# A change to a kernel

A Trainium2 kernel in Tile for eight cores. Each change is traced through the code before it is run; then its result is given, and at the end why.

## The inputs

The reference program's inputs, by name, type and shape, before any split over the cores:

~~~text
x: bfloat16 [16, 1024, 128]
adj: bfloat16 [16, 1024, 1024]
L0_gnn_W: bfloat16 [128, 256]
L0_gnn_b: bfloat16 [128]
L1_gnn_W: bfloat16 [128, 128]
L1_gnn_b: bfloat16 [128]
L2_gnn_We1: bfloat16 [2, 256, 128]
L2_gnn_be1: bfloat16 [2, 128]
L2_gnn_We2: bfloat16 [2, 128, 1]
L2_gnn_be2: bfloat16 [2, 1]
L2_gnn_Wu1: bfloat16 [2, 256, 256]
L2_gnn_bu1: bfloat16 [2, 256]
L2_gnn_Wu2: bfloat16 [2, 256, 128]
L2_gnn_bu2: bfloat16 [2, 128]
L2_gnn_gamma: bfloat16 [2, 128]
L2_gnn_beta: bfloat16 [2, 128]
L3_gnn_W: bfloat16 [128, 128]
L3_gnn_a: bfloat16 [256, 1]
~~~

## The kernel

This version passes the check below.

~~~python
from concourse import bass, mybir
F32 = mybir.dt.float32
BF16 = mybir.dt.bfloat16
F16 = mybir.dt.float16
ALU = mybir.AluOpType
ACT = mybir.ActivationFunctionType
AX = mybir.AxisListType
P = 128
N = 1024
KB = 8
D = 128
LAYERS = 2
OFF_TILE, OFF_NT = 112, 3
DIA_TILE, DIA_NT = 128, 4
NT = (KB - 1) * OFF_NT + DIA_NT
POS_BIAS = -1024.0
EPS = 1e-5
def input_shard_spec():
    full = ("core_a", "core_b", "hbm")
    return {"x": (full, None, None), "adj": (full, None, None)}
class Ctx:
    pass
def block_shape(i, j):
    if i == j:
        return DIA_TILE, DIA_NT
    return OFF_TILE, OFF_NT
def tile_base(i, j):
    return j * OFF_NT + (DIA_NT - OFF_NT if j > i else 0)
def setup_core(c, ins):
    nc = c.nc
    cp = c.const
    ones_f = c.work.tile([P, P], F32, name="ones_f", tag="zr", bufs=2)
    nc.gpsimd.memset(ones_f[:], 1.0)
    idf = c.work.tile([P, P], F32, name="idf", tag="zr", bufs=2)
    nc.gpsimd.affine_select(out=idf[:], in_=ones_f[:], pattern=[[-1, P]], compare_op=ALU.is_equal, fill=0.0, base=0, channel_multiplier=1)
    c.neg_half = cp.tile([P, KB], F32, name="neg_half")
    nc.gpsimd.memset(c.neg_half[:], -0.5)
    tri = c.work.tile([P, P], F32, name="tri", tag="gt", bufs=2)
    nc.gpsimd.affine_select(out=tri[:], in_=ones_f[:], pattern=[[1, P]], compare_op=ALU.is_ge, fill=0.0, base=0, channel_multiplier=-1)
    sub = c.work.tile([P, P], F32, name="sub", tag="gt", bufs=2)
    nc.gpsimd.affine_select(out=sub[:], in_=ones_f[:], pattern=[[-1, P]], compare_op=ALU.is_equal, fill=0.0, base=-1, channel_multiplier=1)
    it = c.work.tile([P, 512], mybir.dt.int32, name="it", tag="wh2")
    nc.gpsimd.iota(it[:], pattern=[[1, 512]], base=1, channel_multiplier=0)
    c.ident = cp.tile([P, P], BF16, name="ident")
    nc.vector.tensor_copy(c.ident[:], idf[:])
    c.ones_row = cp.tile([1, P], BF16, name="ones_row")
    nc.vector.memset(c.ones_row[:], 1.0)
    c.ones_col = cp.tile([P, 1], BF16, name="ones_col")
    nc.vector.memset(c.ones_col[:], 1.0)
    w0 = c.work.tile([P, 256], BF16, name="w0", tag="en")
    nc.scalar.dma_start(out=w0[:], in_=ins["L0_gnn_W"][:, :])
    c.b0 = cp.tile([1, P], BF16, name="b0")
    nc.scalar.dma_start(out=c.b0[:], in_=ins["L0_gnn_b"][:].rearrange("(o d) -> o d", o=1))
    w1 = c.work.tile([P, P], BF16, name="w1", tag="yn", bufs=2)
    nc.scalar.dma_start(out=w1[:], in_=ins["L1_gnn_W"][:, :])
    c.b1 = cp.tile([P, P], BF16, name="b1")
    nc.scalar.dma_start(out=c.b1[:], in_=ins["L1_gnn_b"][:].partition_broadcast(P))
    c.w0t = [transposed(c, w0[:, :P], "w0ta"), transposed(c, w0[:, P:], "w0tb")]
    c.w1t = transposed(c, w1[:], "w1t")
    c.tri_incl = cp.tile([P, P], BF16, name="tri_incl")
    nc.vector.tensor_copy(c.tri_incl[:], tri[:])
    c.tri_strict = cp.tile([P, P], BF16, name="tri_strict")
    nc.vector.tensor_tensor(c.tri_strict[:], tri[:], idf[:], op=ALU.subtract)
    c.iota_b = cp.tile([P, 512], F16, name="iota_b")
    nc.vector.tensor_scalar(c.iota_b[:], it[:], POS_BIAS, None, op0=ALU.add)
    c.bias_id = cp.tile([P, P], BF16, name="bias_id")
    nc.vector.tensor_scalar(c.bias_id[:], idf[:], POS_BIAS, None, op0=ALU.mult)
    c.dmat = cp.tile([P, P], BF16, name="dmat")
    nc.vector.tensor_tensor(c.dmat[:], idf[:], sub[:], op=ALU.subtract)
    c.ends = cp.tile([P, 2, KB, KB], F32, name="ends")
def transposed(c, src, name, tag=None):
    nc = c.nc
    ps = c.psum.tile([P, P], BF16, name="tp_ps", tag="m")
    nc.tensor.transpose(ps[:], src, c.ident[:])
    t = c.work.tile([P, P], BF16, name=name, tag=tag) if tag else c.const.tile([P, P], BF16, name=name)
    nc.vector.tensor_copy(t[:], ps[:])
    return t
def setup_rest(c, ins):
    nc = c.nc
    cp = c.const
    def load(ap, shape, name):
        t = cp.tile(shape, BF16, name=name)
        nc.scalar.dma_start(out=t[:], in_=ap)
        return t
    we1 = load(ins["L2_gnn_We1"].rearrange("l (h p) d -> p (l h) d", p=P), [P, 4, P], "we1")
    wu1 = load(ins["L2_gnn_Wu1"].rearrange("l (h p) d -> p (l h) d", p=P), [P, 4, 256], "wu1")
    wu2 = load(ins["L2_gnn_Wu2"].rearrange("l (h p) d -> p (l h) d", p=P), [P, 4, P], "wu2")
    be1 = load(ins["L2_gnn_be1"].rearrange("(o l) d -> o l d", o=1), [1, 2, P], "be1")
    bu2 = load(ins["L2_gnn_bu2"].rearrange("(o l) d -> o l d", o=1), [1, 2, P], "bu2")
    bu1b = load(ins["L2_gnn_bu1"].rearrange("l (h p) -> p (l h)", p=P), [P, 4], "bu1b")
    bu1 = cp.tile([P, 4], F32, name="bu1")
    nc.vector.tensor_copy(bu1[:], bu1b[:])
    we2 = load(ins["L2_gnn_We2"].rearrange("l p o -> p (l o)"), [P, 2], "we2")
    be2 = load(ins["L2_gnn_be2"].rearrange("l o -> (l o)").partition_broadcast(P), [P, 2], "be2")
    hbe2 = cp.tile([P, 2], F32, name="hbe2")
    nc.vector.tensor_scalar(hbe2[:], be2[:], 0.5, None, op0=ALU.mult)
    gamma = load(ins["L2_gnn_gamma"].rearrange("l d -> (l d)").partition_broadcast(P), [P, 256], "gamma")
    beta = load(ins["L2_gnn_beta"].rearrange("l d -> (l d)").partition_broadcast(P), [P, 256], "beta")
    ls = range(LAYERS)
    c.we1a = [we1[:, 2 * l, :] for l in ls]
    c.we1b = [we1[:, 2 * l + 1, :] for l in ls]
    c.wu1 = [[wu1[:, 2 * l + h, :] for h in range(2)] for l in ls]
    c.wu2 = [[wu2[:, 2 * l + h, :] for h in range(2)] for l in ls]
    c.be1 = [be1[:, l, :] for l in ls]
    c.bu2 = [bu2[:, l, :] for l in ls]
    c.bu1 = [[bu1[:, 2 * l + h:2 * l + h + 1] for h in range(2)] for l in ls]
    c.we2 = [we2[:, l:l + 1] for l in ls]
    c.hbe2 = [hbe2[:, l:l + 1] for l in ls]
    c.gamma = [gamma[:, l * P:(l + 1) * P] for l in ls]
    c.beta = [beta[:, l * P:(l + 1) * P] for l in ls]
    c.capm = cp.tile([P, KB, KB], F32, name="capm")
    nc.gpsimd.memset(c.capm[:], float(OFF_TILE * OFF_NT) + POS_BIAS)
    nc.gpsimd.memset(c.capm[:].rearrange("p a b -> p (a b)")[:, 0:KB * KB:KB + 1], float(DIA_TILE * DIA_NT) + POS_BIAS)
    c.w3x = cp.tile([P, P + 1], BF16, name="w3x")
    nc.scalar.dma_start(out=c.w3x[:, :P], in_=ins["L3_gnn_W"][:, :])
    av = cp.tile([P, 2], BF16, name="av")
    nc.scalar.dma_start(out=av[:], in_=ins["L3_gnn_a"][:, :].rearrange("(t p) o -> p (t o)", p=P))
    w3t = transposed(c, c.w3x[:, :P], "w3t", "pT")
    ps = c.psum.tile([P, 2], F32, name="wa_ps", tag="m")
    nc.tensor.matmul(ps[:], w3t[:], av[:], start=True, stop=True)
    nc.vector.tensor_copy(c.w3x[:, P:P + 1], ps[:, 0:1])
    c.wa2 = cp.tile([P, P], BF16, name="wa2")
    nc.vector.tensor_copy(c.wa2[:], ps[:, 1:2].to_broadcast([P, P]))
def ln_half(c, ys, name):
    nc = c.nc
    st = c.small.tile([P, 4, 6], F32, name=name + "_st", tag="bn_st")
    mv = c.small.tile([P, 4, 2], F32, name=name + "_mv", tag="bn_mv", bufs=3)
    for q, y in enumerate(ys):
        nc.vector.bn_stats(st[:, q, :], y)
        nc.vector.bn_aggr(mv[:, q, :], st[:, q, :])
    ve = c.small.tile([P, 4], F32, name=name + "_ve", tag="bn_ve")
    nc.vector.tensor_scalar(ve[:], mv[:, :, 1], EPS, None, op0=ALU.add)
    rstd = c.small.tile([P, 4], F32, name=name + "_rs", tag="bn_rs", bufs=3)
    nc.gpsimd.tensor_tensor(rstd[:], ve[:], c.neg_half[:, :4], op=ALU.pow)
    return mv, rstd
def ln_relu(c, x, pool, tag):
    nc = c.nc
    h = pool.tile([P, KB, D], BF16, name="h_" + tag, tag=tag)
    for hf in range(2):
        mv, rstd = ln_half(c, [x[:, 4 * hf + q, :] for q in range(4)], "ln")
        for q in range(4):
            nc.vector.tensor_scalar(h[:, 4 * hf + q, :], x[:, 4 * hf + q, :], mv[:, q, 0:1], rstd[:, q:q + 1], op0=ALU.subtract, op1=ALU.mult)
        sl = h[:, 4 * hf:4 * hf + 4, :]
        nc.vector.tensor_scalar(sl, sl, 0.0, None, op0=ALU.max)
    return h
def transpose_feat(c, h, name, tag):
    nc = c.nc
    t = c.work.tile([P, N], BF16, name=name, tag=tag)
    for hf in range(2):
        ps = c.psum.tile([P, 512], BF16, name="tf_ps", tag="m")
        for kk in range(4):
            nc.tensor.transpose(ps[:, kk * P:(kk + 1) * P], h[:, 4 * hf + kk, :], c.ident[:])
        nc.scalar.copy(t[:, hf * 512:(hf + 1) * 512], ps[:])
    return t
def load_strip(c, adj_b, k):
    t = c.work.tile([P, N], BF16, name="strip", tag="strip", bufs=2)
    c.nc.gpsimd.dma_start(out=t[:], in_=adj_b[k * P:(k + 1) * P, :])
    return t
def slot_view(big, i, j):
    st, nt = block_shape(i, j)
    tb = tile_base(i, j)
    return big[i][:, tb:tb + nt, :st]
def build_strip(c, b, adj_b, adjT, i, psum_tag):
    nc = c.nc
    mask = load_strip(c, adj_b, i)
    nc.vector.tensor_scalar(mask[:], mask[:], 0.0, None, op0=ALU.not_equal)
    maskT = c.work.tile([P, KB, P], BF16, name="maskT", tag="maskT")
    nc.vector.tensor_scalar(maskT[:], adjT[i][:], 0.0, None, op0=ALU.not_equal)
    cnt_ps = c.psum.tile([P, KB], F32, name="cnt_ps", tag="m")
    for j in range(KB):
        nc.tensor.matmul(cnt_ps[:, j:j + 1], maskT[:, j, :], c.ones_col[:], start=True, stop=True)
    cnt = c.small.tile([P, KB], BF16, name="cnt", tag="cnt")
    nc.vector.tensor_copy(cnt[:], cnt_ps[:])
    st_ps = c.psum.tile([P, KB], F32, name="st_ps", tag="m")
    nc.tensor.matmul(st_ps[:], c.tri_strict[:], cnt[:], start=True, stop=True)
    start = c.small.tile([P, KB], F32, name="start", tag="start")
    nc.vector.tensor_scalar(start[:], st_ps[:], POS_BIAS, None, op0=ALU.add)
    nc.vector.tensor_tensor(c.ends[:, b, i, :], start[:], cnt[:], op=ALU.add)
    posm = c.work.tile([P, KB, P], F16, name="posm", tag="posm")
    for h in range(2):
        pos_ps = c.psum.tile([P, 4, P], F32, name="pos_ps", tag="m")
        nc.tensor.matmul(pos_ps[:], c.bias_id[:], mask[:, h * 512:(h + 1) * 512], start=True, stop=False)
        nc.tensor.matmul(pos_ps[:], c.tri_strict[:], cnt[:, 4 * h:4 * h + 4].unsqueeze(2).to_broadcast([P, 4, P]), start=False, stop=False)
        for jj in range(4):
            nc.tensor.matmul(pos_ps[:, jj, :], maskT[:, 4 * h + jj, :], c.tri_incl[:], start=False, stop=(jj == 3))
        nc.scalar.copy(posm[:, 4 * h:4 * h + 4, :], pos_ps[:])
    for j in range(KB):
        st, nt = block_shape(i, j)
        cap = st * nt
        pn = slot_view(c.pn, i, j)
        pm = slot_view(c.pm, i, j)
        gt = c.work.tile([P, cap], BF16, name="gt", tag="gt", bufs=2)
        nc.vector.tensor_scalar(gt[:], c.iota_b[:, :cap], start[:, j:j + 1], None, op0=ALU.is_gt)
        pn_ps = c.psum.tile([P, nt, st], F32, name="pn_ps", tag="z", bufs=3)
        nc.tensor.matmul(pn_ps[:], c.dmat[:], gt[:].rearrange("p (t s) -> p t s", s=st), start=True, stop=True)
        nc.scalar.copy(pn, pn_ps[:])
        rt = c.psum.tile([P, nt, st], F32, name="rt", tag=psum_tag, bufs=3 if psum_tag == "z" else 2)
        nc.tensor.matmul(rt[:], posm[:, j, :], pn, start=True, stop=True)
        nc.vector.tensor_tensor(pm, rt[:], c.iota_b[:, :cap].rearrange("p (t s) -> p t s", s=st), op=ALU.is_equal)
def edge_messages(c, l, xb, ab, adjT, msgT, hook):
    nc = c.nc
    for i in range(KB):
        sc = c.sc[i % 4]
        for j in range(KB):
            st, nt = block_shape(i, j)
            tb = tile_base(i, j)
            z = c.psum.tile([P, nt, st], F32, name="z", tag="z", bufs=3)
            nc.tensor.matmul(z[:], ab[:, 0, i, :], slot_view(c.pn, i, j), start=True, stop=False)
            nc.tensor.matmul(z[:], ab[:, 1, j, :], slot_view(c.pm, i, j), start=False, stop=True)
            zr = c.work.tile([P, nt, st], BF16, name="zr", tag="zr", bufs=2)
            nc.scalar.activation(zr[:], z[:], ACT.Relu)
            for t in range(nt):
                nc.tensor.matmul(sc[:st, tb + t:tb + t + 1], zr[:, t, :], c.we2[l], start=True, stop=True)
        th = c.small.tile([P, NT], F32, name="th", tag="th")
        nc.scalar.activation(th[:], sc, ACT.Tanh, bias=c.hbe2[l], scale=0.5)
        w = c.small.tile([P, NT, 2], BF16, name="w", tag="w")
        nc.vector.tensor_scalar(w[:], th[:].unsqueeze(2).to_broadcast([P, NT, 2]), 0.5, 0.5, op0=ALU.mult, op1=ALU.add)
        ut = c.work.tile([P, KB, P], BF16, name="ut", tag="ut")
        for h in range(2):
            t0 = tile_base(i, 4 * h)
            t1 = tile_base(i, 4 * h + 4) if h == 0 else NT
            n = t1 - t0
            nT = c.ring.tile([P, 13, P], BF16, name="nT", tag="nT")
            mT = c.ring.tile([P, 13, P], BF16, name="mT", tag="mT")
            nc.sync.dma_start_transpose(out=mT[:, :n, :], in_=c.pm[i][:, t0:t1, :])
            nc.sync.dma_start_transpose(out=nT[:, :n, :], in_=c.pn[i][:, t0:t1, :])
            mv = mT[:, :n, :].rearrange("p t (a b) -> p t a b", b=2)
            nc.vector.tensor_tensor(mv, mv, w[:, t0:t1, :].unsqueeze(2).to_broadcast([P, n, P // 2, 2]), op=ALU.mult)
            u = c.psum.tile([P, 4, P], F32, name="u", tag="u")
            for jj in range(4):
                j = 4 * h + jj
                st, nt = block_shape(i, j)
                tb = tile_base(i, j) - t0
                for t in range(nt):
                    nc.tensor.matmul(u[:, jj, :], mT[:st, tb + t, :], nT[:st, tb + t, :], start=(t == 0), stop=(t == nt - 1))
            nc.vector.tensor_tensor(ut[:, 4 * h:4 * h + 4, :], u[:], adjT[i][:, 4 * h:4 * h + 4, :], op=ALU.mult)
        mp = c.psum.tile([P, P], F32, name="mp", tag="m")
        for j in range(KB):
            nc.tensor.matmul(mp[:], xb[:, j, :], ut[:, j, :], start=(j == 0), stop=(j == KB - 1))
        nc.scalar.copy(msgT[:, i * P:(i + 1) * P], mp[:])
        if hook:
            hook(l * KB + i)
def dense_messages(c, l, xb, xT, adjT, msgT):
    nc = c.nc
    abT = []
    for q, w in enumerate((c.we1a[l], c.we1b[l])):
        t = c.dn.tile([P, N], F32, name=f"abT{q}", tag=f"abT{q}")
        for h in range(2):
            sl = slice(h * 512, (h + 1) * 512)
            ps = c.psum.tile([P, 512], F32, name="abT_ps", tag="m")
            nc.tensor.matmul(ps[:], w[:], xT[:, sl], start=True, stop=(q == 1))
            if q == 0:
                nc.tensor.matmul(ps[:], c.be1[l], c.ones_wide[:], start=False, stop=True)
            nc.scalar.copy(t[:, sl], ps[:])
        abT.append(t)
    aT, bT = abT
    for i in range(KB):
        ut = c.work.tile([P, KB, P], BF16, name="ut", tag="ut")
        a_i = c.dn.tile([P, P], F32, name="a_i", tag="a_i")
        nc.vector.tensor_copy(a_i[:], aT[:, i * P:(i + 1) * P])
        with tc_loop(c, P) as n:
            r = c.dn.tile([P, N], BF16, name="r", tag="r")
            nc.scalar.activation(r[:], bT[:], ACT.Relu, bias=a_i[:, bass.ds(n, 1)], scale=1.0)
            s_ps = c.psum.tile([P, KB], F32, name="s_ps", tag="m")
            for j in range(KB):
                nc.tensor.matmul(s_ps[:, j:j + 1], r[:, j * P:(j + 1) * P], c.we2[l], start=True, stop=True)
            sg = c.dn.tile([P, KB], F32, name="sg", tag="sg")
            nc.scalar.activation(sg[:], s_ps[:], ACT.Tanh, bias=c.hbe2[l], scale=0.5)
            nc.vector.tensor_scalar(sg[:], sg[:], 0.5, 0.5, op0=ALU.mult, op1=ALU.add)
            nc.vector.tensor_tensor(ut[:, :, bass.ds(n, 1)], sg[:].unsqueeze(2), adjT[i][:, :, bass.ds(n, 1)], op=ALU.mult)
        mp = c.psum.tile([P, P], F32, name="mp", tag="m")
        for j in range(KB):
            nc.tensor.matmul(mp[:], xb[:, j, :], ut[:, j, :], start=(j == 0), stop=(j == KB - 1))
        nc.scalar.copy(msgT[:, i * P:(i + 1) * P], mp[:])
def tc_loop(c, n):
    return c.tc.For_i(0, n)
def gnn_layer(c, l, x, xb, adjT, dense, hook):
    nc = c.nc
    xT = transpose_feat(c, xb, "xT", "xT")
    msgT = c.work.tile([P, N], BF16, name="msgT", tag="msgT")
    if dense:
        dense_messages(c, l, xb, xT, adjT, msgT)
    else:
        ab = c.work.tile([P, 2, KB, D], BF16, name="ab", tag="t4")
        for q, w in enumerate((c.we1a[l], c.we1b[l])):
            for h in range(2):
                ps = c.psum.tile([P, 4, D], F32, name="ab_ps", tag="m")
                for kk in range(4):
                    k = 4 * h + kk
                    nc.tensor.matmul(ps[:, kk, :], xT[:, k * P:(k + 1) * P], w[:], start=True, stop=(q == 1))
                    if q == 0:
                        nc.tensor.matmul(ps[:, kk, :], c.ones_row[:], c.be1[l], start=False, stop=True)
                nc.scalar.copy(ab[:, q, 4 * h:4 * h + 4, :], ps[:])
        edge_messages(c, l, xb, ab, adjT, msgT, hook)
    h2 = c.work.tile([P, 2, N], BF16, name="h2", tag="t4")
    last = l == LAYERS - 1
    if not last:
        xn = c.xbp.tile([P, KB, D], BF16, name="xn", tag="xb")
    for h in range(2):
        sl = slice(h * 512, (h + 1) * 512)
        for kt in range(2):
            ps = c.psum.tile([P, 512], F32, name="h2_ps", tag="m")
            nc.tensor.matmul(ps[:], c.wu1[l][0][:, kt * P:(kt + 1) * P], xT[:, sl], start=True, stop=False)
            nc.tensor.matmul(ps[:], c.wu1[l][1][:, kt * P:(kt + 1) * P], msgT[:, sl], start=False, stop=True)
            nc.scalar.activation(h2[:, kt, sl], ps[:], ACT.Relu, bias=c.bu1[l][kt], scale=1.0)
        y = c.psum.tile([P, 4, D], F32, name="y_ps", tag="m")
        for kk in range(4):
            k = 4 * h + kk
            for kt in range(2):
                nc.tensor.matmul(y[:, kk, :], h2[:, kt, k * P:(k + 1) * P], c.wu2[l][kt][:], start=(kt == 0), stop=False)
            nc.tensor.matmul(y[:, kk, :], c.ident[:], xb[:, k, :], start=False, stop=False)
            nc.tensor.matmul(y[:, kk, :], c.ones_row[:], c.bu2[l], start=False, stop=True)
        mv, rstd = ln_half(c, [y[:, kk, :] for kk in range(4)], "l2")
        for kk in range(4):
            k = 4 * h + kk
            yn = c.work.tile([P, D], F32, name="yn", tag="yn", bufs=2)
            nc.vector.scalar_tensor_tensor(yn[:], y[:, kk, :], mv[:, kk, 0:1], c.gamma[l], op0=ALU.subtract, op1=ALU.mult)
            if last:
                nc.vector.scalar_tensor_tensor(x[:, k, :], yn[:], rstd[:, kk:kk + 1], x[:, k, :], op0=ALU.mult, op1=ALU.add)
            else:
                nc.vector.scalar_tensor_tensor(xn[:, k, :], yn[:], rstd[:, kk:kk + 1], c.beta[l], op0=ALU.mult, op1=ALU.add)
    return None if last else xn
class Batch:
    def __init__(self, c, ins, b, dense=False):
        self.c, self.nc, self.b, self.dense = c, c.nc, b, dense
        self.xin_b, self.adj_b = ins["x"][b], ins["adj"][b]
    def load_adjT(self):
        self.adjT = []
        for k in range(KB):
            t = self.c.work.tile([P, KB, P], BF16, name="adjT", tag="adjT", bufs=8)
            self.nc.sync.dma_start_transpose(out=t[:], in_=self.adj_b[k * P:(k + 1) * P, :])
            self.adjT.append(t)
    def layer0(self):
        c, nc = self.c, self.nc
        xin = c.work.tile([P, KB, D], BF16, name="xin", tag="TA")
        nc.sync.dma_start(out=xin[:], in_=self.xin_b.rearrange("(k p) d -> p k d", p=P))
        x = self.x = c.work.tile([P, KB, D], F32, name="x", tag="x", bufs=2)
        nc.scalar.copy(x[:], xin[:])
        h0 = ln_relu(c, xin, c.work, "hA")
        snT = c.work.tile([P, N], BF16, name="snT", tag="gA")
        deg = c.small.tile([P, KB], F32, name="deg", tag="deg")
        sn_ps = [c.psum.tile([P, 512], F32, name=f"sn_ps{h}", tag="m") for h in range(2)]
        for k in range(KB):
            if self.b == 0 and not self.dense and k % 3:
                strip = c.ring.tile([P, 13, P], BF16, name="strip0", tag=("nT", "mT")[k % 3 - 1])
                strip = strip[:].rearrange("p t n -> p (t n)")[:, :N]
                nc.gpsimd.dma_start(out=strip, in_=self.adj_b[k * P:(k + 1) * P, :])
            else:
                strip = load_strip(c, self.adj_b, k)[:]
            for h in range(2):
                nc.tensor.matmul(sn_ps[h][:], h0[:, k, :], strip[:, h * 512:(h + 1) * 512], start=(k == 0), stop=(k == KB - 1))
            junk = c.work.tile([P, N], BF16, name="junk", tag="pr")
            nc.scalar.activation(junk[:], strip, ACT.Copy, accum_out=deg[:, k:k + 1])
        for h in range(2):
            nc.scalar.copy(snT[:, h * 512:(h + 1) * 512], sn_ps[h][:])
        h0T = transpose_feat(c, h0, "h0T", "TA")
        rdeg = self.rdeg = c.small.tile([P, KB], F32, name="rdeg", tag="rdeg")
        nc.vector.reciprocal(rdeg[:], deg[:])
        for h in range(2):
            pa = c.psum.tile([P, 4, D], F32, name="pa", tag="m")
            for kk in range(4):
                k = 4 * h + kk
                nc.tensor.matmul(pa[:, kk, :], h0T[:, k * P:(k + 1) * P], c.w0t[0][:], start=True, stop=False)
                nc.tensor.matmul(pa[:, kk, :], c.ones_row[:], c.b0[:], start=False, stop=True)
            t0 = c.work.tile([P, 4, D], F32, name="t0", tag="p2")
            nc.scalar.copy(t0[:], pa[:])
            pb = c.psum.tile([P, 4, D], F32, name="pb", tag="m")
            for kk in range(4):
                k = 4 * h + kk
                nc.tensor.matmul(pb[:, kk, :], snT[:, k * P:(k + 1) * P], c.w0t[1][:], start=True, stop=True)
            for kk in range(4):
                k = 4 * h + kk
                nc.vector.scalar_tensor_tensor(t0[:, kk, :], pb[:, kk, :], rdeg[:, k:k + 1], t0[:, kk, :], op0=ALU.mult, op1=ALU.add)
            xs = x[:, 4 * h:4 * h + 4, :]
            nc.vector.scalar_tensor_tensor(xs, t0[:], 0.0, xs, op0=ALU.max, op1=ALU.add)
        self.h1 = ln_relu(c, x, c.work, "hA")
    def layer1(self):
        c, nc, x = self.c, self.nc, self.x
        agT = c.work.tile([P, N], BF16, name="agT", tag="gA")
        for h in range(2):
            ag_ps = c.psum.tile([P, 4, P], F32, name="ag_ps", tag="m")
            for kk in range(4):
                for j in range(KB):
                    nc.tensor.matmul(ag_ps[:, kk, :], self.h1[:, j, :], self.adjT[4 * h + kk][:, j, :], start=(j == 0), stop=(j == KB - 1))
            nc.scalar.copy(agT[:, h * 512:(h + 1) * 512], ag_ps[:])
            pa = c.psum.tile([P, 4, D], F32, name="pa1", tag="m")
            for kk in range(4):
                k = 4 * h + kk
                nc.tensor.matmul(pa[:, kk, :], agT[:, k * P:(k + 1) * P], c.w1t[:], start=True, stop=True)
            t1 = c.work.tile([P, 4, D], F32, name="t1", tag="p2")
            for kk in range(4):
                k = 4 * h + kk
                nc.vector.scalar_tensor_tensor(t1[:, kk, :], pa[:, kk, :], self.rdeg[:, k:k + 1], c.b1[:], op0=ALU.mult, op1=ALU.add)
            xs = x[:, 4 * h:4 * h + 4, :]
            nc.vector.scalar_tensor_tensor(t1[:], t1[:], 0.01, t1[:], op0=ALU.mult, op1=ALU.max)
            nc.vector.tensor_tensor(xs, xs, t1[:], op=ALU.add)
        self.xb = ln_relu(c, x, c.xbp, "xb")
    def build(self, i, psum_tag):
        build_strip(self.c, self.b, self.adj_b, self.adjT, i, psum_tag)
    def layer2(self, l, hook=None):
        c = self.c
        if l == 0:
            bl = c.beta[LAYERS - 1].unsqueeze(1).to_broadcast([P, KB, D])
            self.nc.gpsimd.tensor_tensor(self.x[:], self.x[:], bl, op=ALU.add)
        self.xb = gnn_layer(self.c, l, self.x, self.xb, self.adjT, self.dense, hook)
    def layer3_begin(self):
        c, nc = self.c, self.nc
        h3 = ln_relu(c, self.x, c.work, "hA")
        h3T = transpose_feat(c, h3, "h3T", "TA")
        wh = self.wh = c.work.tile([P, KB, D + 1], BF16, name="wh", tag="wh")
        nc.gpsimd.memset(wh[:, :, D:], 1.0)
        wh1 = self.wh1 = c.small.tile([P, KB], F32, name="wh1", tag="wh1")
        for k in range(KB):
            ps = c.psum.tile([P, P + 1], F32, name="wh_ps", tag="m")
            nc.tensor.matmul(ps[:], h3T[:, k * P:(k + 1) * P], c.w3x[:], start=True, stop=True)
            nc.scalar.copy(wh[:, k, :D], ps[:, :P])
            nc.vector.tensor_copy(wh1[:, k:k + 1], ps[:, P:P + 1])
        wh2 = self.wh2 = c.work.tile([P, N], F32, name="wh2", tag="wh2")
        for h in range(2):
            ps = c.psum.tile([P, 512], F32, name="wh2_ps", tag="m")
            nc.tensor.matmul(ps[:], c.wa2[:], h3T[:, h * 512:(h + 1) * 512], start=True, stop=True)
            nc.scalar.copy(wh2[:, h * 512:(h + 1) * 512], ps[:])
        self.pT = [None] * KB
    def layer3_scores(self, k, alt=False):
        c, nc = self.c, self.nc
        dsl = slice(k * P, (k + 1) * P)
        adk = load_strip(c, self.adj_b, k)
        nc.gpsimd.tensor_tensor(adk[:, dsl], adk[:, dsl], c.ident[:], op=ALU.add)
        e = c.work.tile([P, N], F32, name="e", tag="t4" if alt else "e")
        nc.vector.scalar_tensor_tensor(e[:], self.wh2[:], self.wh1[:, k:k + 1], adk[:], op0=ALU.add, op1=ALU.mult)
        nc.vector.tensor_scalar(adk[:], adk[:], 0.0, -5e12, op0=ALU.is_le, op1=ALU.mult)
        mx = c.small.tile([P, 1], F32, name="mx", tag="mx")
        nc.vector.tensor_tensor_reduce(out=e[:], in0=e[:], in1=adk[:], scale=1.0, scalar=-3e38, op0=ALU.add, op1=ALU.max, accum_out=mx[:])
        nm = c.small.tile([P, 1], F32, name="nm", tag="nm")
        nc.vector.tensor_scalar(nm[:], mx[:], -1.0, None, op0=ALU.mult)
        nc.vector.scalar_tensor_tensor(nm[:], mx[:], -0.2, nm[:], op0=ALU.mult, op1=ALU.min)
        pr = c.work.tile([P, N], BF16, name="pr", tag="xT" if alt else "pr")
        p2 = c.work.tile([P, N], BF16, name="p2", tag="msgT" if alt else "p2")
        nc.scalar.activation(pr[:], e[:], ACT.Exp, bias=nm[:], scale=1.0)
        nc.scalar.activation(p2[:], e[:], ACT.Exp, bias=nm[:], scale=0.2)
        nc.vector.tensor_tensor(pr[:], pr[:], p2[:], op=ALU.max)
        pT = self.pT[k] = c.work.tile([P, KB, P], BF16, name="pT", tag="ut" if alt else "pT")
        nc.sync.dma_start_transpose(out=pT[:], in_=pr[:])
    def layer3_out(self, k):
        c, nc = self.c, self.nc
        po = c.psum.tile([P, D + 1], F32, name="po", tag="m")
        for j in range(KB):
            nc.tensor.matmul(po[:], self.pT[k][:, j, :], self.wh[:, j, :], start=(j == 0), stop=(j == KB - 1))
        rr = c.small.tile([P, 1], F32, name="rr", tag="rr")
        nc.vector.reciprocal(rr[:], po[:, D:D + 1])
        en = c.work.tile([P, D], F32, name="en", tag="en")
        nc.scalar.activation(en[:], po[:, :D], ACT.Exp, scale=rr[:])
        nc.vector.tensor_scalar(en[:], en[:], 1.0, -1.0, op0=ALU.min, op1=ALU.add)
        nc.vector.scalar_tensor_tensor(en[:], po[:, :D], rr[:], en[:], op0=ALU.mult, op1=ALU.max)
        nc.vector.tensor_tensor(c.obt[:, self.b, k, :], en[:], self.x[:, k, :], op=ALU.add)
def kernel(tc, ins, outs):
    nc = tc.nc
    c = Ctx()
    c.nc, c.tc = nc, tc
    out = outs[0]
    with (
        tc.sbuf_pool(name="const", bufs=1) as c.const,
        tc.sbuf_pool(name="small", bufs=2) as c.small,
        tc.psum_pool(name="psum", bufs=2) as c.psum,
        tc.psum_pool(name="psc", bufs=1) as c.psc,
    ):
        sc = c.psc.tile([P, 4, NT], F32, name="sc")
        nc.vector.memset(sc[:], 0.0)
        c.sc = [sc[:, q, :] for q in range(4)]
        c.obt = c.const.tile([P, 2, KB, D], BF16, name="obt")
        with (
            tc.sbuf_pool(name="slots", bufs=1) as slots,
            tc.sbuf_pool(name="work", bufs=1) as c.work,
            tc.sbuf_pool(name="xbp", bufs=2) as c.xbp,
            tc.sbuf_pool(name="ring", bufs=2) as c.ring,
        ):
            g0, g1 = Batch(c, ins, 0), Batch(c, ins, 1)
            setup_core(c, ins)
            g0.layer0()
            g0.load_adjT()
            g0.layer1()
            setup_rest(c, ins)
            c.pn, c.pm = [], []
            for i in range(KB):
                for lst, nm in ((c.pn, "pn"), (c.pm, "pm")):
                    t = slots.tile([P, NT, P], BF16, name=f"{nm}{i}")
                    nc.gpsimd.memset(t[:, :, OFF_TILE:], 0.0)
                    lst.append(t)
            for i in range(KB):
                g0.build(i, "u")
            g0.layer2(0)
            g1.layer0()
            g0.layer2(1)
            g1.load_adjT()
            g1.layer1()
            for i in range(KB):
                g1.build(i, "z" if i < 3 else "u")
            g0.layer3_begin()
            def hook(s):
                if s % 2 == 0:
                    g0.layer3_scores(s // 2)
                else:
                    g0.layer3_out(s // 2)
            g1.layer2(0, hook)
            g1.layer2(1, hook)
            g1.layer3_begin()
            g1.layer3_scores(0)
            for k in range(KB):
                if k + 1 < KB:
                    g1.layer3_scores(k + 1, alt=(k + 1) % 2 == 1)
                g1.layer3_out(k)
        with tc.sbuf_pool(name="recv", bufs=1) as recv_pool:
            every_t = recv_pool.tile([P, 8, 2 * N], BF16, name="every")
            every = every_t[:]
            nc.vector.tensor_copy(every[:, 0, 0:1], c.obt[:, 1, KB - 1, D - 1:D])
            with tc.collective(replica_groups=[list(range(8))], shared_outs=[every], sems=1) as cc:
                (recv,) = cc.sems
                cc.remote_dma_broadcast_einops(every, c.obt[:].rearrange("p b k d -> p (b k d)"), remote_sem=recv, repeat="R p f -> S p R f")
                cc.wait_inc(recv, 16, acquire=[every])
            for r in range(8):
                nc.sync.dma_start(
                    out=out[2 * r:2 * r + 2].rearrange("b (k p) d -> p (b k) d", p=P),
                    in_=every[:, r, :].rearrange("p (k d) -> p k d", d=D),
                )
~~~

## The check

Each version is built for the chip and then run in the instruction-level simulator with its race detector on. The run must end, and the outputs must be finite and agree with the reference within bounds. A version can fail by a data race, a semaphore race, a deadlock, NaN or inf, wrong values, a read of memory that it has not written, or a refusal by the build. The simulator fills memory that was never written with NaN and refuses most reads of bytes that still belong to an earlier tile. Tile gives a tile its slot at its first write; tiles of one tag take their slots in the order in which the code first writes them, while other ready work may be reordered; a deadlock over slots is found when the kernel is built.

## Change 1, to the kernel above

~~~diff
--- before.py
+++ after.py
@@ -33,8 +33,6 @@
     nc.gpsimd.memset(ones_f[:], 1.0)
     idf = c.work.tile([P, P], F32, name="idf", tag="zr", bufs=2)
     nc.gpsimd.affine_select(out=idf[:], in_=ones_f[:], pattern=[[-1, P]], compare_op=ALU.is_equal, fill=0.0, base=0, channel_multiplier=1)
-    c.neg_half = cp.tile([P, KB], F32, name="neg_half")
-    nc.gpsimd.memset(c.neg_half[:], -0.5)
     tri = c.work.tile([P, P], F32, name="tri", tag="gt", bufs=2)
     nc.gpsimd.affine_select(out=tri[:], in_=ones_f[:], pattern=[[1, P]], compare_op=ALU.is_ge, fill=0.0, base=0, channel_multiplier=-1)
     sub = c.work.tile([P, P], F32, name="sub", tag="gt", bufs=2)
@@ -118,9 +116,9 @@
     w3t = transposed(c, c.w3x[:, :P], "w3t", "pT")
     ps = c.psum.tile([P, 2], F32, name="wa_ps", tag="m")
     nc.tensor.matmul(ps[:], w3t[:], av[:], start=True, stop=True)
-    nc.vector.tensor_copy(c.w3x[:, P:P + 1], ps[:, 0:1])
+    nc.vector.tensor_scalar(c.w3x[:, P:P + 1], ps[:, 0:1], -1.0, None, op0=ALU.mult)
     c.wa2 = cp.tile([P, P], BF16, name="wa2")
-    nc.vector.tensor_copy(c.wa2[:], ps[:, 1:2].to_broadcast([P, P]))
+    nc.vector.tensor_scalar(c.wa2[:], ps[:, 1:2].to_broadcast([P, P]), -1.0, None, op0=ALU.mult)
 def ln_half(c, ys, name):
     nc = c.nc
     st = c.small.tile([P, 4, 6], F32, name=name + "_st", tag="bn_st")
@@ -160,25 +158,27 @@
     st, nt = block_shape(i, j)
     tb = tile_base(i, j)
     return big[i][:, tb:tb + nt, :st]
-def build_strip(c, b, adj_b, adjT, i, psum_tag):
-    nc = c.nc
+def build_strip(c, b, adj_b, adjT, i, tags):
+    nc = c.nc
+    s_tag, pn_tag, rt_tag = tags
+    nb = {"m": 2, "z": 3, "u": 2}
     mask = load_strip(c, adj_b, i)
     nc.vector.tensor_scalar(mask[:], mask[:], 0.0, None, op0=ALU.not_equal)
     maskT = c.work.tile([P, KB, P], BF16, name="maskT", tag="maskT")
     nc.vector.tensor_scalar(maskT[:], adjT[i][:], 0.0, None, op0=ALU.not_equal)
-    cnt_ps = c.psum.tile([P, KB], F32, name="cnt_ps", tag="m")
+    cnt_ps = c.psum.tile([P, KB], F32, name="cnt_ps", tag=s_tag, bufs=nb[s_tag])
     for j in range(KB):
         nc.tensor.matmul(cnt_ps[:, j:j + 1], maskT[:, j, :], c.ones_col[:], start=True, stop=True)
     cnt = c.small.tile([P, KB], BF16, name="cnt", tag="cnt")
     nc.vector.tensor_copy(cnt[:], cnt_ps[:])
-    st_ps = c.psum.tile([P, KB], F32, name="st_ps", tag="m")
+    st_ps = c.psum.tile([P, KB], F32, name="st_ps", tag=s_tag, bufs=nb[s_tag])
     nc.tensor.matmul(st_ps[:], c.tri_strict[:], cnt[:], start=True, stop=True)
     start = c.small.tile([P, KB], F32, name="start", tag="start")
     nc.vector.tensor_scalar(start[:], st_ps[:], POS_BIAS, None, op0=ALU.add)
     nc.vector.tensor_tensor(c.ends[:, b, i, :], start[:], cnt[:], op=ALU.add)
     posm = c.work.tile([P, KB, P], F16, name="posm", tag="posm")
     for h in range(2):
-        pos_ps = c.psum.tile([P, 4, P], F32, name="pos_ps", tag="m")
+        pos_ps = c.psum.tile([P, 4, P], F32, name="pos_ps", tag=s_tag, bufs=nb[s_tag])
         nc.tensor.matmul(pos_ps[:], c.bias_id[:], mask[:, h * 512:(h + 1) * 512], start=True, stop=False)
         nc.tensor.matmul(pos_ps[:], c.tri_strict[:], cnt[:, 4 * h:4 * h + 4].unsqueeze(2).to_broadcast([P, 4, P]), start=False, stop=False)
         for jj in range(4):
@@ -191,15 +191,15 @@
         pm = slot_view(c.pm, i, j)
         gt = c.work.tile([P, cap], BF16, name="gt", tag="gt", bufs=2)
         nc.vector.tensor_scalar(gt[:], c.iota_b[:, :cap], start[:, j:j + 1], None, op0=ALU.is_gt)
-        pn_ps = c.psum.tile([P, nt, st], F32, name="pn_ps", tag="z", bufs=3)
+        pn_ps = c.psum.tile([P, nt, st], F32, name="pn_ps", tag=pn_tag, bufs=nb[pn_tag])
         nc.tensor.matmul(pn_ps[:], c.dmat[:], gt[:].rearrange("p (t s) -> p t s", s=st), start=True, stop=True)
         nc.scalar.copy(pn, pn_ps[:])
-        rt = c.psum.tile([P, nt, st], F32, name="rt", tag=psum_tag, bufs=3 if psum_tag == "z" else 2)
+        rt = c.psum.tile([P, nt, st], F32, name="rt", tag=rt_tag, bufs=nb[rt_tag])
         nc.tensor.matmul(rt[:], posm[:, j, :], pn, start=True, stop=True)
         nc.vector.tensor_tensor(pm, rt[:], c.iota_b[:, :cap].rearrange("p (t s) -> p t s", s=st), op=ALU.is_equal)
 def edge_messages(c, l, xb, ab, adjT, msgT, hook):
     nc = c.nc
-    for i in range(KB):
+    def scores(i):
         sc = c.sc[i % 4]
         for j in range(KB):
             st, nt = block_shape(i, j)
@@ -215,6 +215,12 @@
         nc.scalar.activation(th[:], sc, ACT.Tanh, bias=c.hbe2[l], scale=0.5)
         w = c.small.tile([P, NT, 2], BF16, name="w", tag="w")
         nc.vector.tensor_scalar(w[:], th[:].unsqueeze(2).to_broadcast([P, NT, 2]), 0.5, 0.5, op0=ALU.mult, op1=ALU.add)
+        return w
+    w_next = scores(0)
+    for i in range(KB):
+        w = w_next
+        if i + 1 < KB:
+            w_next = scores(i + 1)
         ut = c.work.tile([P, KB, P], BF16, name="ut", tag="ut")
         for h in range(2):
             t0 = tile_base(i, 4 * h)
@@ -323,23 +329,25 @@
 class Batch:
     def __init__(self, c, ins, b, dense=False):
         self.c, self.nc, self.b, self.dense = c, c.nc, b, dense
+        self.adjT = []
         self.xin_b, self.adj_b = ins["x"][b], ins["adj"][b]
-    def load_adjT(self):
-        self.adjT = []
-        for k in range(KB):
+    def load_adjT(self, ks=range(KB)):
+        for k in ks:
             t = self.c.work.tile([P, KB, P], BF16, name="adjT", tag="adjT", bufs=8)
             self.nc.sync.dma_start_transpose(out=t[:], in_=self.adj_b[k * P:(k + 1) * P, :])
             self.adjT.append(t)
-    def layer0(self):
+    def layer0_begin(self):
         c, nc = self.c, self.nc
         xin = c.work.tile([P, KB, D], BF16, name="xin", tag="TA")
         nc.sync.dma_start(out=xin[:], in_=self.xin_b.rearrange("(k p) d -> p k d", p=P))
         x = self.x = c.work.tile([P, KB, D], F32, name="x", tag="x", bufs=2)
         nc.scalar.copy(x[:], xin[:])
-        h0 = ln_relu(c, xin, c.work, "hA")
-        snT = c.work.tile([P, N], BF16, name="snT", tag="gA")
+        self.h0 = ln_relu(c, xin, c.work, "hA")
+    def layer0_gather(self, tag):
+        c, nc, h0 = self.c, self.nc, self.h0
+        snT = self.snT = c.work.tile([P, N], BF16, name="snT", tag="gA")
         deg = c.small.tile([P, KB], F32, name="deg", tag="deg")
-        sn_ps = [c.psum.tile([P, 512], F32, name=f"sn_ps{h}", tag="m") for h in range(2)]
+        sn_ps = [c.psum.tile([P, 512], F32, name=f"sn_ps{h}", tag=tag, bufs=3 if tag == "z" else 2) for h in range(2)]
         for k in range(KB):
             if self.b == 0 and not self.dense and k % 3:
                 strip = c.ring.tile([P, 13, P], BF16, name="strip0", tag=("nT", "mT")[k % 3 - 1])
@@ -353,10 +361,12 @@
             nc.scalar.activation(junk[:], strip, ACT.Copy, accum_out=deg[:, k:k + 1])
         for h in range(2):
             nc.scalar.copy(snT[:, h * 512:(h + 1) * 512], sn_ps[h][:])
-        h0T = transpose_feat(c, h0, "h0T", "TA")
         rdeg = self.rdeg = c.small.tile([P, KB], F32, name="rdeg", tag="rdeg")
         nc.vector.reciprocal(rdeg[:], deg[:])
-        for h in range(2):
+        self.h0T = transpose_feat(c, h0, "h0T", "TA")
+    def layer0_out(self, halves):
+        c, nc, x, snT, rdeg, h0T = self.c, self.nc, self.x, self.snT, self.rdeg, self.h0T
+        for h in halves:
             pa = c.psum.tile([P, 4, D], F32, name="pa", tag="m")
             for kk in range(4):
                 k = 4 * h + kk
@@ -373,11 +383,12 @@
                 nc.vector.scalar_tensor_tensor(t0[:, kk, :], pb[:, kk, :], rdeg[:, k:k + 1], t0[:, kk, :], op0=ALU.mult, op1=ALU.add)
             xs = x[:, 4 * h:4 * h + 4, :]
             nc.vector.scalar_tensor_tensor(xs, t0[:], 0.0, xs, op0=ALU.max, op1=ALU.add)
-        self.h1 = ln_relu(c, x, c.work, "hA")
-    def layer1(self):
-        c, nc, x = self.c, self.nc, self.x
-        agT = c.work.tile([P, N], BF16, name="agT", tag="gA")
-        for h in range(2):
+        if 1 in halves:
+            self.h1 = ln_relu(c, x, c.work, "hA")
+            self.agT = c.work.tile([P, N], BF16, name="agT", tag="gA")
+    def layer1(self, halves):
+        c, nc, x, agT = self.c, self.nc, self.x, self.agT
+        for h in halves:
             ag_ps = c.psum.tile([P, 4, P], F32, name="ag_ps", tag="m")
             for kk in range(4):
                 for j in range(KB):
@@ -394,9 +405,10 @@
             xs = x[:, 4 * h:4 * h + 4, :]
             nc.vector.scalar_tensor_tensor(t1[:], t1[:], 0.01, t1[:], op0=ALU.mult, op1=ALU.max)
             nc.vector.tensor_tensor(xs, xs, t1[:], op=ALU.add)
-        self.xb = ln_relu(c, x, c.xbp, "xb")
-    def build(self, i, psum_tag):
-        build_strip(self.c, self.b, self.adj_b, self.adjT, i, psum_tag)
+        if 1 in halves:
+            self.xb = ln_relu(c, x, c.xbp, "xb")
+    def build(self, i, tags):
+        build_strip(self.c, self.b, self.adj_b, self.adjT, i, tags)
     def layer2(self, l, hook=None):
         c = self.c
         if l == 0:
@@ -421,24 +433,24 @@
             nc.tensor.matmul(ps[:], c.wa2[:], h3T[:, h * 512:(h + 1) * 512], start=True, stop=True)
             nc.scalar.copy(wh2[:, h * 512:(h + 1) * 512], ps[:])
         self.pT = [None] * KB
-    def layer3_scores(self, k, alt=False):
+    def layer3_scores(self, k, alt=False, pool_max=True):
         c, nc = self.c, self.nc
         dsl = slice(k * P, (k + 1) * P)
         adk = load_strip(c, self.adj_b, k)
         nc.gpsimd.tensor_tensor(adk[:, dsl], adk[:, dsl], c.ident[:], op=ALU.add)
         e = c.work.tile([P, N], F32, name="e", tag="t4" if alt else "e")
         nc.vector.scalar_tensor_tensor(e[:], self.wh2[:], self.wh1[:, k:k + 1], adk[:], op0=ALU.add, op1=ALU.mult)
-        nc.vector.tensor_scalar(adk[:], adk[:], 0.0, -5e12, op0=ALU.is_le, op1=ALU.mult)
-        mx = c.small.tile([P, 1], F32, name="mx", tag="mx")
-        nc.vector.tensor_tensor_reduce(out=e[:], in0=e[:], in1=adk[:], scale=1.0, scalar=-3e38, op0=ALU.add, op1=ALU.max, accum_out=mx[:])
+        nc.vector.tensor_scalar(adk[:], adk[:], 0.0, 5e12, op0=ALU.is_le, op1=ALU.mult)
+        mn = c.small.tile([P, 1], F32, name="mn", tag="mn")
+        nc.vector.tensor_tensor_reduce(out=e[:], in0=e[:], in1=adk[:], scale=1.0, scalar=3e38, op0=ALU.add, op1=ALU.min, accum_out=mn[:])
         nm = c.small.tile([P, 1], F32, name="nm", tag="nm")
-        nc.vector.tensor_scalar(nm[:], mx[:], -1.0, None, op0=ALU.mult)
-        nc.vector.scalar_tensor_tensor(nm[:], mx[:], -0.2, nm[:], op0=ALU.mult, op1=ALU.min)
+        nc.vector.scalar_tensor_tensor(nm[:], mn[:], 0.2, mn[:], op0=ALU.mult, op1=ALU.min)
         pr = c.work.tile([P, N], BF16, name="pr", tag="xT" if alt else "pr")
         p2 = c.work.tile([P, N], BF16, name="p2", tag="msgT" if alt else "p2")
-        nc.scalar.activation(pr[:], e[:], ACT.Exp, bias=nm[:], scale=1.0)
-        nc.scalar.activation(p2[:], e[:], ACT.Exp, bias=nm[:], scale=0.2)
-        nc.vector.tensor_tensor(pr[:], pr[:], p2[:], op=ALU.max)
+        nc.scalar.activation(pr[:], e[:], ACT.Exp, bias=nm[:], scale=-1.0)
+        nc.scalar.activation(p2[:], e[:], ACT.Exp, bias=nm[:], scale=-0.2)
+        eng = nc.gpsimd if pool_max else nc.vector
+        eng.tensor_tensor(pr[:], pr[:], p2[:], op=ALU.max)
         pT = self.pT[k] = c.work.tile([P, KB, P], BF16, name="pT", tag="ut" if alt else "pT")
         nc.sync.dma_start_transpose(out=pT[:], in_=pr[:])
     def layer3_out(self, k):
@@ -449,10 +461,11 @@
         rr = c.small.tile([P, 1], F32, name="rr", tag="rr")
         nc.vector.reciprocal(rr[:], po[:, D:D + 1])
         en = c.work.tile([P, D], F32, name="en", tag="en")
+        v1 = c.work.tile([P, D], F32, name="v1", tag="yn", bufs=2)
         nc.scalar.activation(en[:], po[:, :D], ACT.Exp, scale=rr[:])
-        nc.vector.tensor_scalar(en[:], en[:], 1.0, -1.0, op0=ALU.min, op1=ALU.add)
-        nc.vector.scalar_tensor_tensor(en[:], po[:, :D], rr[:], en[:], op0=ALU.mult, op1=ALU.max)
-        nc.vector.tensor_tensor(c.obt[:, self.b, k, :], en[:], self.x[:, k, :], op=ALU.add)
+        nc.scalar.activation(v1[:], po[:, :D], ACT.Identity, scale=rr[:], bias=1.0)
+        nc.vector.scalar_tensor_tensor(en[:], en[:], 1.0, v1[:], op0=ALU.min, op1=ALU.max)
+        nc.vector.scalar_tensor_tensor(c.obt[:, self.b, k, :], en[:], -1.0, self.x[:, k, :], op0=ALU.add, op1=ALU.add)
 def kernel(tc, ins, outs):
     nc = tc.nc
     c = Ctx()
@@ -475,26 +488,43 @@
             tc.sbuf_pool(name="ring", bufs=2) as c.ring,
         ):
             g0, g1 = Batch(c, ins, 0), Batch(c, ins, 1)
+            c.neg_half = c.const.tile([P, KB], F32, name="neg_half")
+            nc.gpsimd.memset(c.neg_half[:], -0.5)
+            g0.layer0_begin()
             setup_core(c, ins)
-            g0.layer0()
             g0.load_adjT()
-            g0.layer1()
-            setup_rest(c, ins)
+            g0.layer0_gather("m")
             c.pn, c.pm = [], []
             for i in range(KB):
                 for lst, nm in ((c.pn, "pn"), (c.pm, "pm")):
                     t = slots.tile([P, NT, P], BF16, name=f"{nm}{i}")
                     nc.gpsimd.memset(t[:, :, OFF_TILE:], 0.0)
                     lst.append(t)
+            g0.layer0_out((0, 1))
+            g0.layer1((0, 1))
+            setup_rest(c, ins)
             for i in range(KB):
-                g0.build(i, "u")
-            g0.layer2(0)
-            g1.layer0()
-            g0.layer2(1)
-            g1.load_adjT()
-            g1.layer1()
-            for i in range(KB):
-                g1.build(i, "z" if i < 3 else "u")
+                g0.build(i, ("u", "z", "z") if i < 2 else ("m", "z", "u"))
+            g1.layer0_begin()
+            def hook_a(s):
+                if s == 0:
+                    g1.layer0_gather("z")
+                elif s == 2:
+                    g1.layer0_out((0,))
+                elif s == 3:
+                    g1.layer0_out((1,))
+            def hook_b(s):
+                i = s - KB
+                g1.load_adjT((i,))
+                if i >= 2:
+                    g1.build(i - 2, ("m", "m", "u"))
+                if i == 4:
+                    g1.layer1((0,))
+            g0.layer2(0, hook_a)
+            g0.layer2(1, hook_b)
+            g1.layer1((1,))
+            g1.build(6, ("m", "z", "u"))
+            g1.build(7, ("m", "z", "u"))
             g0.layer3_begin()
             def hook(s):
                 if s % 2 == 0:
~~~

### Trace

1. Hunks in order.
 - `neg_half` leaves `setup_core`.
 - `w3x` column P and `wa2` are written with factor -1.
 - `build_strip` takes three PSUM tags, with `nb` = m 2, z 3, u 2.
 - `edge_messages` computes `scores(i + 1)` ahead of row i (tags z, zr, th, w).
 - `load_adjT` takes a list of strips. `layer0` splits into begin, gather and out. `layer1` takes halves.
 - `layer3_scores` works on negated scores (`mn` replaces `mx`), and its max moves to GpSimd.
 - `layer3_out` adds `v1` in tag yn and uses `ACT.Identity`.
 - `kernel` interleaves batch 1 into batch 0's layer 2 through `hook_a` and `hook_b`.

2. Setup order. Does `layer0_begin` read anything that `setup_core` has not yet written? `ln_half` reads `c.neg_half[:, :4]`, and `kernel` now allocates and memsets it first. Nothing there reads `c.ident`. `transpose_feat` does need it, but sits in `layer0_gather`, after `setup_core`. `c.w0t`, `c.b0`, `c.w1t` and `c.b1` also precede `layer0_out` and `layer1`. `setup_rest` still comes before `layer2`. Every name has its writer first.

3. PSUM banks: m 2, z 3, u 2, plus `sc` with 4*25*4 = 400 bytes in one bank, so 8 of 8. Each new use passes the count that its tag already has. The widest tile is 512 fp32 = 2048 bytes, one bank. No tag grows.

4. Build with ("u","z","z"). `cnt_ps`, `st_ps` and the two `pos_ps` pass through u and are each read before the code goes two further. With z for both `pn_ps` and `rt`, j=0 takes z0 and z1, j=1 takes z2, then z0 once `nc.scalar.copy(pn, pn_ps[:])` has freed it. `rt` waits on that copy, which waits on nothing later. With ("m","m","u"), `pn_ps` follows `pos_ps` in m, whose copies into `posm` come earlier. No cycle appears.

5. Pipelined scores. Trip 0: `scores(0)` writes w slot 0, `scores(1)` writes slot 1, row 0 reads slot 0. Trip 1: `scores(2)` needs slot 0, whose readers are the two multiplies of row 0, already issued. Trip 7 skips `scores(8)`. Two buffers suffice. `sc[i % 4]` has four columns groups; row 4 reuses group 0 after the Tanh of row 0. All groups share one bank, so PE writes for row i+1 could meet the ACT read of row i; Tile serializes two engines in the same bank of a tensor. Each score matmul is single with `start=True`, so clearing other bits in that bank loses no partial sum.

6. `hook_a`, s=0: `layer0_gather("z")` takes two z slots for `sn_ps` until the copies to `snT`. No z tile is written by the code between. The z tiles of `scores(2)` come afterwards and use the remaining slot, then the freed ones. Each `sn_ps` has its own bank, so the accumulation over k=0..7 is not cleared by the other one's start. `h0T` takes TA after `xin`, whose readers are the copy and `ln_relu`. `h0` in hA follows batch 0's `h1`, last read in `g0.layer1`.

7. Steps s=2 and s=3 run `layer0_out` on halves 0 and 1. `snT` (gA), `h0T` (TA) and `rdeg` stay live; layer 2 of batch 0 uses none of these tags. `h1` is written in hA at s=3, after `h0` was last read by the gather's transpose. `agT` is only created there; its first write is in `layer1((0,))`, later than the last read of `snT`.

8. `hook_b`: s = 8..15, i = 0..7. `load_adjT((i,))` needs a free adjT slot among eight. Is `g0.adjT[i]` finished? Its last read is the `ut` multiply of row i in layer 1, emitted for both halves before the hook. The transposes of row i+1 come behind this DMA in the code, but its slot waits only on row i. No circular wait. All transposes, adjT included, go out on SP, a single stream.

9. Are slots overwritten too early? At i=2 `build(0)` writes `pn[0]` and `pm[0]`; batch 0's last reads are `scores(0)` and row 0's two transposes at l=1, all emitted. At i=7 `build(5)` likewise. Builds 6 and 7 follow the layer. Columns 112 to 127 of off tiles stay zero from the memset, and the diagonal tiles sit at the same base for both batches. `scores(i + 1)` running ahead reads rows above i-2, of batch 0.

10. `layer1((0,))` at i=4 reads `adjT[0..3]`, loaded at i=0..3. `layer1((1,))` after the layer reads 4..7, all loaded. `self.xb` is then written as the third xb tile, when batch 0's first xb is long read. `h3` takes hA only in `g0.layer3_begin`, after `h1` is finished.

11. Signs. `wh1` and `wh2` are negated through `w3x` and `wa2`, so e' = -e. Masked entries get +5e12. `mn` = -max(e). The old shift was min(-mx, -0.2 mx); the new one is min(0.2 mn, mn), equal. `scale=-1.0` and `-0.2` restore e, and masked exponents are about -1e12 or lower, giving 0. The min starts from 3e38, finite in fp32. The value columns `w3x[:, :P]` are not negated. Values match.

12. GpSimd max reads `pr` and `p2`, both SBUF, so the ban on PSUM does not bite. It writes `pr` before the SP transpose, which Tile orders.

13. Output: max(min(exp,1), v+1) - 1 + x equals the old max(min(exp,1)-1, v) + x. `v1` is 512 bytes in yn, the tag's existing size; the two-slot tag is used there before `g1.layer2`'s own `yn` tiles, between them or after them, each read soon. `bias=1.0` on ScalarE: the Trainium skill states that scale and bias may be immediates or [128,1] pointers. How the builder materialises 1.0 is not printed.

14. Weighing. No read precedes its write, tags are taken in an order that frees them, and the algebra is preserved. The riskiest new access is `build(i - 2)` overwriting slots inside batch 0's last layer; `if i >= 2:` with the row's transposes already issued closes it. The residue is builder acceptance of the Identity bias and the min reduction. The forecast is a pass.

Verdict before the run: it passes the check (chance of passing: 84 in 100).

### Result

The version was refused by the build.

~~~text
AssertionError: tensor_tensor on nc.gpsimd: max with in0 dt.bfloat16, in1 dt.bfloat16 and out dt.bfloat16 has no Pool-engine datapath: with a floating-point out the Pool engine runs only pow, or add, subtract and mult on floating-point inputs (neuron-cc: NCC_IBIR766 "the Pool engine only supports pow/add/subtract/mult for float TensorTensor", or NCC_IXCG966 / NCC_IXCG083 when in0 is a 32- or 64-bit integer); use nc.vector.tensor_tensor
~~~

## Trying a fix

The message refuses a `tensor_tensor` on `nc.gpsimd`: max with `in0`, `in1` and out all bfloat16. In `layer3_scores`, `pr` and `p2` are BF16 tiles, and the change set off the refusal with `eng = nc.gpsimd if pool_max else nc.vector`, where `pool_max=True` is the default and no printed call passes another value. With a floating-point out, Pool runs only pow, or add, subtract and mult on floating-point inputs, so placing both operands in SBUF does not help. The max has to run on an engine that has it, and the message names `nc.vector.tensor_tensor`. Changing the dtype would leave a float max. The other printed Pool `tensor_tensor` ops are pow and add, both on the allowed list. The switch `pool_max` then has no legal true value, so it goes too.

~~~diff
--- before.py
+++ after.py
@@ -434,5 +434,5 @@
             nc.scalar.copy(wh2[:, h * 512:(h + 1) * 512], ps[:])
         self.pT = [None] * KB
-    def layer3_scores(self, k, alt=False, pool_max=True):
+    def layer3_scores(self, k, alt=False):
         c, nc = self.c, self.nc
         dsl = slice(k * P, (k + 1) * P)
@@ -450,6 +450,5 @@
         nc.scalar.activation(pr[:], e[:], ACT.Exp, bias=nm[:], scale=-1.0)
         nc.scalar.activation(p2[:], e[:], ACT.Exp, bias=nm[:], scale=-0.2)
-        eng = nc.gpsimd if pool_max else nc.vector
-        eng.tensor_tensor(pr[:], pr[:], p2[:], op=ALU.max)
+        nc.vector.tensor_tensor(pr[:], pr[:], p2[:], op=ALU.max)
         pT = self.pT[k] = c.work.tile([P, KB, P], BF16, name="pT", tag="ut" if alt else "pT")
         nc.sync.dma_start_transpose(out=pT[:], in_=pr[:])
~~~

VectorE ran this same BF16 max in the kernel that passes, so the refusal closes, and the patch changes no tile, tag or PSUM count. What remains is what the refusal may have hidden: `ACT.Identity` with `bias=1.0` in `layer3_out`, first reached after the refused line, and a slot deadlock or race from `hook_a` and `hook_b`. The printed slot order and the sign algebra hold on recounting, so a pass is the likelier end. Chance of passing: 85 in 100.

The patched version passed the check.

The pass confirms that the bf16 max on Pool was what stopped the build. It also shows that `ACT.Identity` with `bias=1.0`, the min reduction and the two hooks hold in the check. No run tested any of these alone, and the patched version was not run on a chip. The patch cures the fault by giving up one part of the change, the max on GpSimd.

## Why change 1 failed

The deciding rule comes from the build's message: what GpSimd may run in a `tensor_tensor` depends on the operation together with the dtypes, and a floating-point `max` is outside it. The Trainium skill's page "GPSIMD Engine Reference" lists elementwise add/mul/max on a tile as VectorE work; that is advice on the choice of engine, while the refusal rests on the rule in the message. Before the change the max was issued as `nc.vector.tensor_tensor`, which kept it clear of the rule.

On a chip. The build refuses this version, so no program exists and nothing reaches a chip.

The trace in hindsight. Step 12 stopped short: "GpSimd max reads `pr` and `p2`, both SBUF, so the ban on PSUM does not bite." That is true of PSUM, but the step tested only the memory of the operands and their ordering, and did not ask whether Pool runs the operation. The printed code offered a warning: every other Pool `tensor_tensor` is a `pow` or an `add`, and every other elementwise `max` is on `nc.vector`. That does not state the rule, but it marks the line as the only one that gives Pool a `max`.

Step 14 then put the builder risk on the Identity bias and the min reduction alone and forecast a pass, and both the limit on the risk and the forecast were wrong. The patched version keeps both and passes, so neither was a fault for the check.

Step 9 miscounts: row 0 has four transposes at l=1, two in each of the two halves, not two. All four are still emitted before `build(0)` at i=2, so its conclusion stands.

To carry over. When a `tensor_tensor` moves from `nc.vector` to `nc.gpsimd`, check its operation and dtypes against what Pool runs, besides the memory of its operands: by the message, a floating-point output allows only `pow`, or `add`, `subtract` and `mult` on floating-point inputs.
